# A change to a kernel

A Trainium2 kernel in raw Bass. Each change is traced through the code before it is run; then its result is given, and at the end why.

## The inputs

From the reference program:

~~~python
kernel_name = 'mk_gps_d1_gnn_r8_17e58e'
~~~

The reference program's inputs, by name, type and shape:

~~~text
x: float32 [1250, 512]
src: int32 [21250]
dst: int32 [21250]
edge_weight: float32 [21250]
L0_gnn_Wm: float32 [512, 256]
L0_gnn_bm: float32 [256]
L0_gnn_W1: float32 [512, 128]
L0_gnn_b1: float32 [128]
L0_gnn_gamma: float32 [128]
L0_gnn_beta: float32 [128]
L0_gnn_W2: float32 [128, 512]
L0_gnn_b2: float32 [512]
L0_mix_Wq: float32 [512, 512]
L0_mix_bq: float32 [512]
L0_mix_Wk: float32 [512, 512]
L0_mix_bk: float32 [512]
L0_mix_Wv: float32 [512, 512]
L0_mix_bv: float32 [512]
L0_mix_Wp: float32 [512, 512]
L0_mix_bp: float32 [512]
L0_ffn_Ws: float32 [512, 8]
L0_ffn_bs: float32 [8]
L0_ffn_W1: float32 [8, 512, 256]
L0_ffn_b1: float32 [8, 256]
L0_ffn_W2: float32 [8, 256, 512]
L0_ffn_b2: float32 [8, 512]
~~~

## The kernel

This version passes the check below. Parts that the changes do not touch are left out, as marked.

~~~python
from contextlib import ExitStack
import numpy as np
import concourse.bass as bass
import concourse.mybir as mybir
F32 = mybir.dt.float32
I32 = mybir.dt.int32
F16 = mybir.dt.float16
BF16 = mybir.dt.bfloat16
F32R = mybir.dt.float32r
ALU = mybir.AluOpType
ACT = mybir.ActivationFunctionType
X = mybir.AxisListType.X
N, D, NE = 1250, 512, 21250
TP, NT = 125, 10
KD = D // 128
H, DH = 8, 64
MD, GH = D // 2, D // 4
E, F = 8, 256
KF = F // 128
EC = NE // TP
CH = 128
NC = (N + E * (CH - 1)) // CH
# ... lines 23 to 25 left out
R_P, R_RS, R_NM = D, D + 1, D + 2
LN_EPS = 1e-5
WIN = 250
NW = N // WIN
AW = WIN + 1
NB = NT * NW
LC = 20
NL = -(-EC // LC)
NBH = NB // 2
NCH = (NE + NB * (CH - 1)) // CH + 1
# ... lines 36 to 44 stand in the diff
PB, DB, LEAD = 4, 4, 3
WB0, WBANKS, IDLE_IN, IDLE_OUT = 2, 4, 6, 7
TRASH, SPARE = NB * AW, 4
HALF = 112
MOE_UP = 12
RUN_UP = 22
DT = 6
CONSTS, CW = {}, 0
for _n, _w in (("ident", 128), ("ones", 128), ("cols", WIN), ("buck", NB), ("chunks", 2), ("trash", 1),
               ("tag", NT), ("prefer", NT * E), ("chunk", NC * E), ("eps", 1)):
# ... lines 55 to 57 left out
for _n, _w in (("before", 128), ("buck", 2 * NB), ("cols", WIN), ("ones", TP)):
# ... lines 59 to 76 left out
PAIRS = NCH // 2
BATCHES = [(0, 1), (1, 2), (2, 4)] + [(i, min(i + PB, PAIRS)) for i in range(4, PAIRS, PB)]
LOTS = [(i * LC, min(i * LC + LC, EC)) for i in range(NL)]
MARKED = (3, 6, 8, 9)
def build(nc, x, edge_src, edge_dst, edge_w, consts, halves, biases, small, fold, wqkv, wp, bvt, w1f, w2f, b2f, out):
    with ExitStack() as ctx:
        def sb(name, shape, dt=F32):
            return ctx.enter_context(nc.sbuf_tensor(name, shape, dt))
        def sem(name):
            return ctx.enter_context(nc.semaphore(name))
        slots = nc.dram_tensor("slots", [SLOTS, RW], F32).ap()
# ... lines 88 to 96 left out
        def const(name):
            a, w = CONSTS[name]
            return cst[:, a:a + w]
        def half(name):
            a, w = HALVES[name]
            return hlf[:, a:a + w]
# ... lines 103 to 108 left out
        ident, ones = const("ident"), const("ones")
        ones_row, zero_col = half("ones")[0:1, :], half("before")[0:1, 0:1]
        base = (nc.sbuf_usable_end - 4 * REGION) // 32 * 32
        def place(name, col, shape, dt=F32):
            return nc.alloc_sbuf_tensor_at(name, shape, dt, offset=base + 4 * col)
# ... lines 114 to 128 left out
        E0 = 34264
        hot = place("hot", E0, [TP, NL, NB, LC], F16)
        record = place("record", E0 + 4504, [TP, EC, RW])
        s_hi = place("s_hi", E0 + 4848, [TP, EC], I32)
        slot_i = place("slot_i", E0 + 5024, [TP, EC], I32)
        row_i = place("row_i", E0 + 5200, [TP, EC], I32)
        lot_tmp = place("lot_tmp", E0 + 5376, [TP, LC])
        bucket = place("bucket", E0 + 5400, [TP, NL * LC], F16)
        src_i = place("src_i", E0 + 5496, [TP, EC], I32)
        dst_i = place("dst_i", E0 + 5672, [TP, EC], I32)
        d_hi = place("d_hi", E0 + 5848, [TP, EC], I32)
# ... lines 140 to 159 stand in the diff
        hidc = place("hidc", 26064, [128, 2, WIN])
        hid = place("hid", 26568, [TP, 2, 2, GH])
        hidT = place("hidT", 27080, [128, 2, WIN])
        upd = place("upd", 27584, [TP, 2, D])
        x2T = place("x2T", 28608, [128, 2, KD, TP])
        w1_sb = [place("w1a", 36568, [128, KD // 2, E * F]), place("w1b", 20480, [128, KD // 2, E * F])]
        w2_hi = place("w2_hi", 0, [128, KF, E * D], F32R)
        w2_raw = place("w2_raw", 8192, [128, KF, E * D])
        w2_lo = place("w2_lo", 8192, [128, KF, E * D], F32R)
        b2_sb = place("b2_sb", 16384, [128, E * D])
        row_hot = place("row_hot", 25136, [TP, NT, CH], F16)
# ... lines 171 to 173 left out
        hT = place("hT", 26376, [128, 2, KF, CH])
        hT_hi = place("hT_hi", 26888, [128, 2, KF, CH], F32R)
        hT_lo = place("hT_lo", 27400, [128, 2, KF, CH], F32R)
# ... lines 177 to 182 left out
        xsT = place("xsT", 30680, [128, 2, KD, CH])
# ... lines 184 to 188 left out
        std = sb("std", [TP, NT])
        rstd = sb("rstd", [TP, NT])
        nmr = sb("nmr", [TP, NT])
        x_sum = sb("x_sum", [TP, 3, NT - DT])
        factors = sb("factors", [TP, NT, 4])
        hmax = sb("hmax", [TP, 2, H])
        hsum = sb("hsum", [TP, 2, H])
        hrec = sb("hrec", [TP, 2, H])
        ctxd = sb("ctxd", [128, 4, 130])
        rden = sb("rden", [TP, 2, 2, 2])
# ... lines 199 to 206 stand in the diff
        rs = sb("rs", [TP, NT])
        rse = sb("rse", [TP, NT])
        rinv = sb("rinv", [TP, NT])
        valid = sb("valid", [TP, NT])
        oh16 = sb("oh16", [TP, NT, E], F16)
        best = sb("best", [TP, NT])
        lmax = sb("lmax", [TP, NT])
        psm = sb("psm", [TP, NT])
        cnt_i = sb("cnt_i", [TP, 2, E], I32)
        cnt = sb("cnt", [TP, 4, E])
# ... lines 217 to 226 left out
        bank = [banks[:, i, :] for i in range(8)]
        def ctx_at(k):
            return bank[7][:, k * 129:(k + 1) * 129] if k < 3 else bank[2][:, 0:129]
        def num_at(t, half):
            return bank[((3, 2), (4, 7))[t % 2][half]][0:TP, 0:260].rearrange("p (k n) -> p k n", k=2)
        def turn_at(n):
            return bank[n % 3]
        def hid_at(w):
            return bank[3 + w][:, 0:WIN]
# ... lines 236 to 239 left out
        def piece(a, i):
            half = E * D // 2
            return a[:, i // 2, i % 2 * half:(i % 2 + 1) * half]
# ... lines 243 to 256 left out
        zeros_set, top_col, top_row, top_val, top_bc, top_sb, w_exp = (
            sem("zeros_set"), sem("top_col"), sem("top_row"), sem("top_val"), sem("top_bc"), sem("top_sb"), sem("w_exp"))
# ... lines 259 to 261 left out
        pick_ok, lot_ok = sem("pick_ok"), sem("lot_ok")
# ... lines 263 to 273 left out
        num_ps, num_used, ao_ok, aoT_ps, aoT_ok, mix_ps, mix_ok = (
            sem("num_ps"), sem("num_used"), sem("ao_ok"), sem("aoT_ps"), sem("aoT_ok"), sem("mix_ps"), sem("mix_ok"))
        key_ok, sort_hot, sort_ps, table_ok, part_ok, rest_ok, col_ok, one_ok, batch_ok, chunk_ps, win_ok = (
            sem("key_ok"), sem("sort_hot"), sem("sort_ps"), sem("table_ok"), sem("part_ok"), sem("rest_ok"),
            sem("col_ok"), sem("one_ok"), sem("batch_ok"), sem("chunk_ps"), sem("win_ok"))
# ... lines 279 to 309 left out
        def _(sp):
            def edges(v):
                return v.rearrange("(p c) -> p c", p=TP)
            split(sp, lambda a, b: src_i[a:b], lambda a, b: edges(edge_src)[a:b], ld_edge)
            split(sp, lambda a, b: dst_i[a:b], lambda a, b: edges(edge_dst)[a:b], ld_edge)
            split(sp, lambda a, b: wraw[a:b], lambda a, b: edges(edge_w)[a:b], ld_w)
            sp.dma_start(hlf[:, :], halves).then_inc(ld_half, 16)
            sp.dma_start(cst[:, :], consts).then_inc(ld_const, 16)
            sp.wait_ge(zeros_set, 1)
            slots_v = slots.rearrange("(p a n) k -> p a (n k)", p=128, a=6)
            sp.dma_start(slots_v, zeros[:, :].unsqueeze(1).to_broadcast([128, 6, 72])).then_inc(slot_zero, 16)
            xv = x.rearrange("(t p) d -> p t d", p=TP)
            for h in range(2):
                t0 = 5 * h
                split(sp, lambda a, b: rec[a:b, t0:t0 + 5, :], lambda a, b: xv[a:b, t0:t0 + 5, :], ld_x[h])
            for i in range(3):
                a = i * D
                sp.dma_start(w_raw[:, :, a:a + D], wqkv[:, :, a:a + D]).then_inc(ld_wm[i], 16)
                if i == 0:
                    sp.dma_start(fld[:, :], fold).then_inc(ld_fold, 16)
            sp.dma_start(bia[:, 0:BIAS1], biases[0:BIAS1].partition_broadcast(128)).then_inc(ld_bias, 16)
            sp.dma_start(wp_raw[:, :, :], wp).then_inc(ld_wp, 16)
            sp.dma_start(bv_col[:, :], bvt).then_inc(ld_wp, 16)
            sp.dma_start(bia[:, BIAS1:BIAS2], biases[BIAS1:BIAS2].partition_broadcast(128)).then_inc(ld_bias2, 16)
            sp.dma_start(sml[:, :], small).then_inc(ld_small, 16)
# ... lines 335 to 341 stand in the diff
                sp.dma_start(piece(w2_raw, i), piece(w2f, i)).then_inc(ld_w2k[i], 16)
            sp.dma_start(w1_sb[1][:, :, :], w1f[:, KD // 2:KD, :]).then_inc(ld_w1, 16)
            sp.dma_start(b2_sb[:, :], b2f.partition_broadcast(128)).then_inc(ld_b2, 16)
            for t in range(NT):
                sp.wait_ge(x1_ok, t + 1)
                split(sp, lambda a, b: x1_rows[t * TP + a:t * TP + b, 0:D], lambda a, b: rec[a:b, t, :], x1_st)
            sp.wait_ge(fac_ok, 1)
            sp.dma_start(x1_rows.rearrange("(t p) n -> p t n", p=TP)[:, :, D:W_ROW],
                         factors[:, :, :]).then_inc(fac_st, 16)
        @block.gpsimd
        def _(pool):
            pool.memset(zeros[:, :], 0.0).then_inc(zeros_set, 1)
            pool.wait_ge(slot_zero, 16)
            pool.wait_ge(w_exp, 1)
            pool.wait_ge(key_ok, 1)
            for i, (a, b) in enumerate(LOTS):
                if a < P0:
                    pool.wait_ge(lot_ok, i + 1)
                for c in range(a, min(b, P0)):
                    pool.indirect_dma_start(slots, bass.IndirectOffsetOnAxis(ap=row_i[:, c:c + 1], axis=0),
                                            record[:, c, :], None).then_inc(slot_st, 16)
# ... lines 363 to 383 left out
        def _(pe):
# ... lines 385 to 388 left out
            for i in range(NL):
                pe.wait_ge(hot_ok, next(n for n, m in enumerate(MARKED) if i < m) + 1)
                for h in range(2):
                    mm = pe.matmul(bank[1 + h][:, 0:NBH * LC], half("before")[0:TP, :],
# ... lines 393 to 398 left out
            pe.matmul(bank[3][0:TP, 256:256 + NB], ident[:, TP:TP + 1].to_broadcast([128, TP]), upto[:, :],
                      start=True, stop=True).then_inc(total_ps, 1)
            pe.wait_ge(ld_fold, 16)
            for m in range(KD):
                for k in range(2):
                    mm = pe.matmul(bank[(5, 7)[m // 2]][:, m % 2 * MD:(m % 2 + 1) * MD].rearrange("p (a n) -> p a n", a=2),
                                   wmt[:, k, m * 128:(m + 1) * 128], w1g[:, :, k, :],
                                   start=(k == 0 and m % 2 == 0), stop=(k == 1), skip_group_check=True)
            mm.then_inc(fold_ps, 1)
            pe.wait_ge(top_sb, 1)
            for k in range(2):
                mm = pe.matmul(bank[4][0:TP, 0:MD].rearrange("p (a n) -> p a n", a=2),
                               bm_col[:, k:k + 1].to_broadcast([128, TP]), w1g[:, :, k, :],
# ... lines 412 to 444 left out
            def context(t):
# ... lines 446 to 454 left out
                for k in range(KD):
                    kk = k_sb[:, r, k * 128:(k + 1) * 128]
                    first, last = t == 0 and k == 0, t == NT - 1
                    mm = pe.matmul(ctx_at(k), kk, v_sb[:, r, k, :], start=first or (t == 0 and k == 3), stop=last,
                                   skip_group_check=True)
# ... lines 460 to 469 left out
            def bias_row(k):
                return pe.matmul(bank[6][0:TP, :], bv_col[:, k:k + 1].to_broadcast([128, TP]), wp_raw[:, k, :],
# ... lines 472 to 500 left out
            def mix_out(t):
# ... lines 502 to 508 left out
                split_product(bank[t % 2][0:TP, :],
                              [((xT_hi[:, t % 2, k, :], xT_lo[:, t % 2, k, :]),
                                (wp_hi[:, k, :], wp_lo[:, k, :])) for k in range(KD)]).then_inc(mix_ps, 1)
            attend(0)
            attend(1)
            bias_row(2)
            bias_row(3).then_inc(row_ps, 1)
            ao_turn(0)
            for t in range(NT):
                if t + 2 < NT:
                    attend(t + 2)
                if t + 1 < NT:
                    ao_turn(t + 1)
                mix_out(t)
            pe.wait_ge(num_used, NT)
# ... lines 524 to 533 stand in the diff
            in_bank = [pe.alloc_register(f"in_bank{i}") for i in range(BATCH)]
            new_bank = [pe.alloc_register(f"new_bank{i}") for i in range(BATCH)]
            def read_at(regs, row, c):
                h = 0 if c + BATCH <= TP else 1
                n = min(BATCH, NCH - c)
                pe.load(regs[0:n], at_i[row + h:row + h + 1, c - h * HALF:c - h * HALF + n])
            read_at(new_bank, 2, 0)
            for c in range(NCH):
                if c % BATCH == 0:
                    read_at(in_bank, 0, c)
# ... lines 544 to 550 left out
                pe.matmul(banks[0:TP, bass.ds(b_new, 1), AW + 1:AW + 2], ones_row, zero_col, start=True, stop=False,
                          skip_group_check=True)
# ... lines 553 to 555 left out
                for i in range(WT):
                    mm = pe.matmul(banks[0:TP, bass.ds(b_in, 1), 0:AW], s_hot[:, n % DB, i, p, :, c % 2],
                                   d_hot[:, n % DB, p, :, c % 2], start=False, stop=(i == WT - 1), skip_group_check=True)
# ... lines 559 to 569 left out
            def inward(t):
                for w in range(NW):
                    pe.matmul(hid_at(w), msg[:, t, GH:MD], adjw[:, t, w, 0:WIN], start=(t == 0),
                              stop=False, skip_group_check=True)
            pe.wait_ge(mix_ok, NT)
            pe.wait_ge(win_ok, NCH)
# ... lines 576 to 581 left out
            def outward(w, half_):
                for j in range(5 * half_, 5 * half_ + 5):
                    mm = pe.matmul(hid_at(w), msg[:, j, 0:GH], adjT[:, j, w * WIN:(w + 1) * WIN], start=False,
                                   stop=(j == NT - 1), skip_group_check=True)
# ... lines 586 to 615 left out
            def route(t):
                pe.wait_ge(x2T_ok, t + 1)
                pe.wait_ge(hidT_ok, min(t // 2 + 3, NW))
                for k in range(KD):
                    mm = pe.matmul(bank[1][0:TP, 256 + t * E:256 + (t + 1) * E], x2T[:, t % 2, k, :], ws[:, k, :],
                                   start=(k == 0), stop=(k == KD - 1), skip_group_check=True)
# ... lines 622 to 643 left out
            for t in range(NT):
                n = NT - t
                mm = pe.matmul(bank[7][0:TP, (t + 1) * E:(NT + 1) * E].rearrange("p (a e) -> p a e", a=n),
                               half("ones")[0:TP, :], oh16[:, t:t + 1, :].to_broadcast([TP, n, E]), start=(t == 0),
                               stop=False, skip_group_check=True)
            mm = pe.matmul(bank[7][0:TP, 0:NT * E], half("before")[0:TP, 0:TP], oh16[:, :, :].rearrange("p t e -> p (t e)"),
                           start=False, stop=True, skip_group_check=True)
# ... lines 651 to 655 left out
            for _ in range(MOE_UP):
                pe.matmul(bank[5][:, 0:WIN], ident, const("cols"), start=True, stop=True)
            def xs_turn(c):
# ... lines 659 to 661 left out
                for k in range(KD):
                    mm = pe.transpose(bank[7 * (c % 2)][:, k * CH:(k + 1) * CH], xs[:, c % 2, k * 128:(k + 1) * 128], ident)
# ... lines 664 to 674 left out
            def h_turn(c):
# ... lines 676 to 678 left out
                for f in range(KF):
                    mm = pe.transpose(bank[2][:, f * CH:(f + 1) * CH], h_sb[:, c % 2, f * 128:(f + 1) * 128], ident)
# ... lines 681 to 705 left out
        def _(dve):
            steps = [0]
            def own_step(ins):
                ins.then_inc(v_step, 1)
                steps[0] += 1
                dve.wait_ge(v_step, steps[0])
            dve.wait_ge(ld_edge, 64)
            dve.tensor_scalar(s_hi[:, :], src_i[:, :], float(DIV), None, ALU.mult)
            own_step(dve.tensor_scalar(d_hi[:, :], dst_i[:, :], float(DIV), None, ALU.mult))
            dve.tensor_scalar(s_hi[:, :], s_hi[:, :], 17, None, ALU.logical_shift_right)
            own_step(dve.tensor_scalar(d_hi[:, :], d_hi[:, :], 18, None, ALU.logical_shift_right))
            dve.scalar_tensor_tensor(bucket[:, 0:EC], s_hi[:, :], float(NW), d_hi[:, :], ALU.mult, ALU.add)
            dve.memset(bucket[:, EC:NL * LC], -1.0)
# ... lines 719 to 722 left out
            for i, b in enumerate(MARKED):
                a = MARKED[i - 1] if i else 0
                for n in range(a, b):
                    shape = [TP, NB, LC // 2, 2]
                    last = dve.tensor_tensor(hot[:, n, :, :].rearrange("p b (c j) -> p b c j", j=2),
                                             bucket[:, n * LC:n * LC + LC].rearrange("p (c j) -> p c j", j=2).unsqueeze(1)
                                             .to_broadcast(shape),
                                             half("buck")[0:TP, :].rearrange("p (b j) -> p b j", j=2).unsqueeze(2)
                                             .to_broadcast(shape), ALU.is_equal)
                last.then_inc(hot_ok, 1)
                if i == 0:
                    dve.wait_ge(top_row, 1)
                    own_step(dve.tensor_reduce(top[0:1, 1:2], bank[3][0:1, 0:TP], X, ALU.max))
                    dve.tensor_scalar(top[0:1, 2:3], top[0:1, 1:2], 0.0, -1.0, ALU.max, ALU.mult).then_inc(top_val, 1)
            dve.scalar_tensor_tensor(s_lo[:, :], s_hi[:, :], -float(TP), src_i[:, :], ALU.mult, ALU.add)
            own_step(dve.scalar_tensor_tensor(record[:, :, 0], d_hi[:, :], -float(WIN), dst_i[:, :], ALU.mult, ALU.add))
            dve.scalar_tensor_tensor(record[:, :, 0], s_lo[:, :], float(KEY), record[:, :, 0], ALU.mult,
# ... lines 740 to 749 left out
            own_step(dve.tensor_scalar(pr_i[:, 0, :], bank[3][0:TP, 256:256 + NB], float(CH - 1), None, ALU.add))
            own_step(dve.tensor_scalar(pr_i[:, 1, :], pr_i[:, 0, :], CH.bit_length() - 1, None,
# ... lines 752 to 754 left out
            own_step(dve.tensor_tensor(prs[:, 2, :], prs[:, 1, :], prs[:, 0, :], ALU.subtract))
            dve.wait_ge(count_ok, 1)
            own_step(dve.scalar_tensor_tensor(level[:, :], prs[:, 2, :], float(CH), upto[0:TP, :], ALU.mult, ALU.add))
            def pick(i):
                a, b = LOTS[i]
# ... lines 760 to 762 left out
                own_step(dve.tensor_tensor_scan(flat, flat, marks, 0.0, ALU.max, ALU.add))
                own_step(dve.tensor_copy(level[:, :], run[:, :, LC - 1]))
                own_step(dve.scalar_tensor_tensor(flat, flat, -1.0, marks, ALU.add, ALU.mult))
                with nc.allow_low_precision(reason="whole numbers below SLOTS, one of them not zero"):
                    dve.tensor_reduce(slot_i[:, a:b], run[:, :, 0:b - a].rearrange("p b c -> p c b"), X,
                                      ALU.add).then_inc(pick_ok, 1)
                dve.wait_ge(pick_ok, i + 1)
            def finish_lot(i):
                a, b = LOTS[i]
                own_step(dve.tensor_scalar(s_hi[:, a:b], slot_i[:, a:b], CH.bit_length() - 1, None,
                                           ALU.logical_shift_right))
# ... lines 774 to 779 stand in the diff
                dve.bn_stats(stat[:, t, :], rec[:, t, 0:D]).then_inc(stat_ok, 1)
            pick(0)
            finish_lot(0)
            for t in range(DT):
                norm_stats(t)
            def chunk_tables():
                ends = prs[:, 1:2, :].to_broadcast([TP, 2, NB])
                chunks = const("chunks")[0:TP, :].unsqueeze(2).to_broadcast([TP, 2, NB])
                dve.tensor_tensor(of_b[:, 1, :, :], ends, chunks, ALU.is_le)
                dve.tensor_tensor(of_b[:, 2, :, :], ends, chunks, ALU.is_equal)
                own_step(dve.scalar_tensor_tensor(of_b[:, 3, :, :], ends, -1.0, chunks, ALU.add, ALU.is_equal))
                own_step(dve.tensor_reduce(of_c[:, 1:4, :], of_b[:, 1:4, :, :], X, ALU.add))
                dve.tensor_copy(bank_i[:, 0, :], of_c[:, 1, :])
                dve.tensor_scalar(of_c[:, 4, :], of_c[:, 1, :], float(NB - 1), float(AW), ALU.min, ALU.mult)
# ... lines 794 to 796 left out
                own_step(dve.tensor_scalar(of_c[:, 0, :], bank_i[:, 1, :], float(WB0), None, ALU.add))
                dve.scalar_tensor_tensor(of_b[:, 0, 0, 0:2], of_c[:, 0, :], -float(IDLE_IN), of_c[:, 2, :], ALU.add, ALU.mult)
                dve.scalar_tensor_tensor(of_b[:, 0, 0, 2:4], of_c[:, 0, :], -float(IDLE_OUT), of_c[:, 3, :], ALU.add, ALU.mult)
                own_step(dve.scalar_tensor_tensor(of_b[:, 0, 0, 4:6], of_c[:, 4, :], const("trash")[0:TP, :], of_c[:, 3, :],
                                                  ALU.subtract, ALU.mult))
                dve.tensor_scalar(of_c[:, 1, :], of_b[:, 0, 0, 0:2], float(IDLE_IN), None, ALU.add)
                dve.tensor_scalar(of_c[:, 2, :], of_b[:, 0, 0, 2:4], float(IDLE_OUT), None, ALU.add)
                own_step(dve.tensor_scalar(of_c[:, 3, :], of_b[:, 0, 0, 4:6], const("trash")[0:TP, :], None, ALU.add))
# ... lines 805 to 808 left out
            def low_part(i):
                dve.wait_ge(w_hi_ok, i + 1)
                a = i * D
                dve.tensor_tensor(w_lo[:, :, a:a + D], w_raw[:, :, a:a + D], w_hi[:, :, a:a + D],
                                  ALU.subtract).then_inc(w_lo_ok, 1)
# ... lines 814 to 816 left out
            dve.scalar_tensor_tensor(nmr[:, :], mv[:, :, 0], -1.0, rstd[:, :], ALU.mult, ALU.mult).then_inc(rstd_ok, 1)
            def xT_split(t):
                dve.wait_ge(xT_ok, t + 1)
                dve.tensor_tensor(xT_lo[:, t % 2, :, :], bank[0][:, 0:KD * TP].rearrange("p (k n) -> p k n", k=KD),
                                  xT_hi[:, t % 2, :, :], ALU.subtract).then_inc(xT_lo_ok, 1)
# ... lines 822 to 826 left out
            for i in range(2):
                dve.wait_ge(fold_hi, i + 1)
                dve.tensor_tensor(w_lo[:, 2 * i:2 * i + 2, WN:WP], bank[(5, 7)[i]][:, :].rearrange("p (k n) -> p k n", k=2),
                                  w_hi[:, 2 * i:2 * i + 2, WN:WP], ALU.subtract).then_inc(fold_ok, 1)
            own_step(dve.memset(v_sb[:, :, :, 128:129], 1.0))
            dve.wait_ge(ld_bias, 16)
            for t in range(NT):
# ... lines 834 to 844 left out
                if t + 1 < NT:
                    xT_split(t + 1)
                if t == 1:
                    own_step(dve.memset(ctxd[:, :, :], 0.0))
                    dve.engine_nop().then_inc(ctxd_zero, 1)
                if t < 2:
                    pick(t + 1)
                    finish_lot(t + 1)
                elif t == 2:
                    chunk_tables()
# ... lines 855 to 860 stand in the diff
                own_step(dve.reciprocal(hrec[:, :, :], hsum[:, :, :]))
                for i in range(2):
                    last = dve.tensor_tensor(heads[i], heads[i], hrec[:, i, :].unsqueeze(2).to_broadcast([TP, H, DH]),
                                             ALU.mult)
                last.then_inc(soft_ok, 1)
            dve.wait_ge(wp_hi_ok, 1)
            for k in range(KD):
                dve.tensor_tensor(wp_lo[:, k, :], wp_raw[:, k, :], wp_hi[:, k, :], ALU.subtract).then_inc(wp_lo_ok, 1)
            dve.wait_ge(ctx_ps, NT)
            ctx_copies(dve.tensor_copy, 0).then_inc(ctx_ok, 1)
            dve.wait_ge(own_ps, 1)
            dve.tensor_copy(at_i[:, 0:TP], bank[5][0:8, 0:TP]).then_inc(at_ok, 1)
            def aoT_split(t):
                dve.wait_ge(aoT_ok, t + 1)
                dve.tensor_tensor(xT_lo[:, t % 2, :, :], bank[5 + t % 2][:, 0:KD * TP].rearrange("p (k n) -> p k n", k=KD),
                                  xT_hi[:, t % 2, :, :], ALU.subtract).then_inc(aoT_lo_ok, 1)
            def attend(t):
# ... lines 878 to 880 left out
                for hf in range(2):
                    last = dve.reciprocal(rden[:, hf, :, :], num_at(t, hf)[:, :, 128:130])
                own_step(last)
                for hf in range(2):
                    last = dve.tensor_tensor(
                        ao[:, t % 2, hf * 256:(hf + 1) * 256].rearrange("p (k h d) -> p k h d", k=2, h=2),
                        num_at(t, hf)[:, :, 0:128].rearrange("p k (h d) -> p k h d", h=2),
                        rden[:, hf, :, :].unsqueeze(3).to_broadcast([TP, 2, 2, DH]), ALU.mult)
                last.then_inc(num_used, 1)
                dve.wait_ge(num_used, t + 1)
                dve.tensor_tensor(ao[:, t % 2, :], ao[:, t % 2, :], q_sb[:, t, :], ALU.add).then_inc(ao_ok, 1)
            def mix_add(t):
                dve.wait_ge(mix_ps, t + 1)
# ... lines 894 to 897 left out
                    dve.wait_ge(row_ps, 1)
                    dve.wait_ge(ld_bias2, 16)
                    dve.tensor_tensor(bias("p"), bias("p"), bank[6][0:TP, :], ALU.add).then_inc(row_ok, 1)
                if t >= 1:
                    aoT_split(t - 1)
                if t >= 2:
                    mix_add(t - 2)
            aoT_split(NT - 1)
            dve.wait_ge(num_ps, NT)
            dve.wait_ge(m_ps, NT)
# ... lines 908 to 927 stand in the diff
            own_step(dve.tensor_copy(key_i[:, 0, :], table[:, 0, :]))
            own_step(dve.tensor_scalar(key_i[:, 1, :], key_i[:, 0, :], KEY.bit_length() - 1, None, ALU.logical_shift_right))
            dve.tensor_copy(parts[:, 0, :], key_i[:, 1, :])
            dve.scalar_tensor_tensor(parts[:, 1, :], key_i[:, 1, :], -float(KEY), table[:, 0, :], ALU.mult, ALU.add)
            dve.wait_ge(part_ok, 1)
            own_step(dve.tensor_tensor(rest[:, :], table[:, 1, :], parts[:, 2, :], ALU.subtract))
            dve.engine_nop().then_inc(rest_ok, 1)
            dve.wait_ge(col_ok, 1)
            for n, (p0, p1) in enumerate(BATCHES):
                k, r = p1 - p0, n % DB
                def values(i):
                    return parts[:, i, 2 * p0:2 * p1].rearrange("p (a j) -> p a j", j=2).unsqueeze(2)
                if n >= 2:
                    dve.wait_ge(batch_ok, n - 1)
                dve.tensor_tensor(s_one[:, n % 2, 0:k, :, :], col_2[:, 0:TP, :].unsqueeze(1).to_broadcast([128, k, TP, 2]),
                                  values(0).to_broadcast([128, k, TP, 2]), ALU.is_equal).then_inc(one_ok, 1)
                if n >= DB:
                    dve.wait_ge(chunk_ps, 2 * BATCHES[n - DB][1])
                dve.tensor_tensor(d_hot[:, r, 0:k, 0:WIN, :], col_2[:, :, :].unsqueeze(1).to_broadcast([128, k, WIN, 2]),
                                  values(1).to_broadcast([128, k, WIN, 2]), ALU.is_equal)
                if n == 0:
                    dve.wait_ge(part_ok, 2)
                    own_step(dve.tensor_tensor(parts[:, 4, :], rest[:, :], parts[:, 3, :], ALU.subtract))
                dve.wait_ge(one_ok, n + 1)
                for i in range(WT):
                    last = dve.tensor_tensor(s_hot[:, r, i, 0:k, :, :], s_one[:, n % 2, 0:k, :, :],
                                             values(2 + i).to_broadcast([128, k, TP, 2]), ALU.mult)
                last.then_inc(batch_ok, 1)
# ... lines 956 to 959 left out
            dve.wait_ge(win_ok, NCH)
            own_step(dve.tensor_reduce(rs[:, :], adjw[:, :, :, WIN], X, ALU.add))
# ... lines 962 to 972 left out
            def scale_adj(t):
                a = adjw[:, t, :, 0:WIN]
                dve.tensor_scalar(a, a, rinv[:, t:t + 1], None, ALU.mult).then_inc(odd_ok, 1)
# ... lines 976 to 982 left out
            def hid_var(w):
                dve.wait_ge(hn_ps, w + 1)
                for i in range(2):
                    last = dve.bn_stats(stat[:, 2 * w + i, :], bank[0][0:TP, i * GH:(i + 1) * GH])
                own_step(last)
                for i in range(2):
                    last = dve.bn_aggr(mv[:, 2 * w + i, :], stat[:, 2 * w + i, :])
                last.then_inc(hvar_ok, 1)
            def hid_norm(w):
# ... lines 992 to 995 left out
                for i in range(2):
                    t = 2 * w + i
                    last = dve.tensor_scalar(hid[:, w % 2, i, :], bank[0][0:TP, i * GH:(i + 1) * GH], mv[:, t, 0:1],
                                             rstd[:, t:t + 1], ALU.subtract, ALU.mult)
                last.then_inc(hn_ok, 1)
# ... lines 1001 to 1005 left out
            def x1_norm(t):
# ... lines 1007 to 1015 left out
                dve.tensor_scalar(xn[:, t % 2, :], rec[:, t, :], mv[:, t, 0:1], None, ALU.subtract).then_inc(x2_ok, 1)
# ... lines 1017 to 1032 left out
            own_step(dve.scalar_tensor_tensor(factors[:, :, 2], mv[:, :, 0], -1.0, rstd[:, :], ALU.mult, ALU.mult))
            def over_e(a):
                return a.unsqueeze(2).to_broadcast([TP, NT, E])
            dve.wait_ge(log_ps, NT)
            own_step(dve.tensor_tensor(logit[:, :, :], bank[1][0:TP, 256:256 + NT * E].rearrange("p (t e) -> p t e", t=NT),
                                       over_e(rstd[:, :]), ALU.mult))
            own_step(dve.tensor_tensor(logit[:, :, :], logit[:, :, :],
                                       bias("s").unsqueeze(1).to_broadcast([TP, NT, E]), ALU.add))
            own_step(dve.tensor_reduce(lmax[:, :], logit[:, :, :], X, ALU.max))
            dve.tensor_tensor(eq[:, :, :], logit[:, :, :], over_e(lmax[:, :]), ALU.is_equal)
            own_step(dve.tensor_tensor(logit[:, :, :], logit[:, :, :], over_e(lmax[:, :]), ALU.subtract))
            prefer = const("prefer")[0:TP, :].rearrange("p (t e) -> p t e", t=NT)
            dve.memset(cnt[:, 2, :], 0.0).then_inc(log_ok, 1)
            own_step(dve.tensor_tensor(eq[:, :, :], eq[:, :, :], prefer, ALU.mult))
            own_step(dve.tensor_reduce(best[:, :], eq[:, :, :], X, ALU.max))
            dve.tensor_tensor(oh16[:, :, :], prefer, over_e(best[:, :]), ALU.is_equal).then_inc(oh_ok, 1)
            dve.tensor_tensor(oh[:, :, :], prefer, over_e(best[:, :]), ALU.is_equal)
# ... lines 1050 to 1053 left out
            own_step(dve.tensor_scalar(cnt_i[:, 0, :], bank[7][0:TP, NT * E:(NT + 1) * E], float(CH - 1), None, ALU.add))
            own_step(dve.tensor_scalar(cnt_i[:, 1, :], cnt_i[:, 0, :], CH.bit_length() - 1, None,
# ... lines 1056 to 1058 left out
            own_step(dve.tensor_tensor(cnt[:, 3, :], cnt[:, 1, :], cnt[:, 0, :], ALU.subtract))
            own_step(dve.tensor_scalar(cnt[:, 3, :], cnt[:, 3, :], float(CH), None, ALU.mult))
            own_step(dve.tensor_tensor(eq[:, :, :], bank[7][0:TP, 0:NT * E].rearrange("p (t e) -> p t e", t=NT),
                                       cnt[:, 3:4, :].to_broadcast([TP, NT, E]), ALU.add))
            own_step(dve.tensor_tensor(eq[:, :, :], eq[:, :, :], oh[:, :, :], ALU.mult))
            own_step(dve.tensor_reduce(best[:, :], eq[:, :, :], X, ALU.add))
            own_step(dve.tensor_copy(pos_i[:, :], best[:, :]))
            dve.tensor_scalar(rc_i[:, 0, :], pos_i[:, :], CH - 1, None, ALU.bitwise_and)
            own_step(dve.tensor_scalar(rc_i[:, 1, :], pos_i[:, :], CH.bit_length() - 1, None, ALU.logical_shift_right))
            dve.tensor_copy(posf[:, 1, :], rc_i[:, 1, :])
            own_step(dve.tensor_copy(row_2[:, :, :], rc_i[:, 0, :].unsqueeze(2).to_broadcast([TP, NT, 2])))
            shape = [TP, NT, CH // 2, 2]
            dve.tensor_tensor(row_hot[:, :, :].rearrange("p t (c j) -> p t c j", j=2),
                              half("cols")[0:TP, 0:CH].rearrange("p (c j) -> p c j", j=2).unsqueeze(1).to_broadcast(shape),
                              row_2[:, :, :].unsqueeze(2).to_broadcast(shape), ALU.is_equal)
            own_step(dve.tensor_tensor(chunk_hot[:, :, :], const("cols")[0:TP, 0:NC].unsqueeze(1).to_broadcast([TP, NT, NC]),
                                       posf[:, 1, :].unsqueeze(2).to_broadcast([TP, NT, NC]), ALU.is_equal))
            dve.tensor_tensor(chunk_tag[:, :, :], chunk_hot[:, :, :],
                              const("tag")[0:TP, :].unsqueeze(2).to_broadcast([TP, NT, NC]), ALU.mult).then_inc(tab_ok, 1)
            own_step(dve.tensor_tensor(own[:, :, :], cnt[0:1, 1:2, :].to_broadcast([1, NC, E]),
                                       const("chunk")[0:1, :].rearrange("p (c e) -> p c e", c=NC), ALU.is_le))
            own_step(dve.tensor_reduce(ownf[:, :], own[:, :, :], X, ALU.add))
            dve.tensor_scalar(own_i[:, :], ownf[:, :], float(E - 1), None, ALU.min).then_inc(exp_of, 1)
            dve.wait_ge(ctab_ps, 1)
            own_step(dve.tensor_scalar(idf[:, :], bank[6][:, 0:NC], -1.0, float(PADID), ALU.mult, ALU.add))
            dve.tensor_copy(out_i[:, :], idf[:, :])
            dve.tensor_scalar(get_i[:, :], idf[:, :], float(N - 1), None, ALU.min).then_inc(id_ok, 1)
# ... lines 1086 to 1090 left out
            def finish(c):
# ... lines 1092 to 1098 left out
                dve.scalar_tensor_tensor(o_sb[:, c % 2, :], y_sb[:, c % 2, :],
                                         rec_c[:, c % RING, R_P:R_P + 1], rec_c[:, c % RING, 0:D], ALU.mult, ALU.add).then_inc(o_ok, 1)
            def hT_split(c):
                dve.wait_ge(hT_hi_ok, c + 1)
                dve.tensor_tensor(hT_lo[:, c % 2, :, :], hT[:, c % 2, :, :], hT_hi[:, c % 2, :, :],
                                  ALU.subtract).then_inc(hT_lo_ok, 1)
            for i in range(4):
                dve.wait_ge(w2_hi_ok, i + 1)
                dve.tensor_tensor(piece(w2_lo, i), piece(w2_raw, i), piece(w2_hi, i),
                                  ALU.subtract).then_inc(w2_lo_ok, 1)
# ... lines 1109 to 1118 left out
        def _(act):
            act.wait_ge(ld_x[1], 32)
            for t in range(DT, NT):
                last = act.activation(q_sb[:, t, :], rec[:, t, 0:D], ACT.Copy, accum_out=x_sum[:, 0, t - DT:t - DT + 1])
            last.then_inc(sum_ok, 1)
            act.wait_ge(sum_ok, 1)
            act.activation(mv[:, DT:NT, 0], x_sum[:, 0, :], ACT.Copy, scale=1.0 / D)
            act.activation(x_sum[:, 1, :], x_sum[:, 0, :], ACT.Copy, scale=-1.0 / D).then_inc(sum_ok, 1)
            act.wait_ge(sum_ok, 2)
            for t in range(DT, NT):
                last = act.activation(q_sb[:, t - DT, :], rec[:, t, 0:D], ACT.Square, bias=x_sum[:, 1, t - DT:t - DT + 1],
                                      accum_out=x_sum[:, 2, t - DT:t - DT + 1])
            last.then_inc(sum_ok, 1)
            act.wait_ge(sum_ok, 3)
            act.activation(mv[:, DT:NT, 1], x_sum[:, 2, :], ACT.Copy, scale=1.0 / D).then_inc(var_ok, 1)
            act.wait_ge(ld_w, 32)
            act.wait_ge(top_sb, 1)
            act.activation(record[:, :, 1], wraw[:, :], ACT.Exp, bias=top[:, 3:4]).then_inc(w_exp, 1)
            def high_part(i):
                act.wait_ge(ld_wm[i], 16)
                a = i * D
                act.activation(w_hi[:, :, a:a + D], w_raw[:, :, a:a + D], ACT.Copy).then_inc(w_hi_ok, 1)
            high_part(0)
            act.activation(std[:, 0:1], const("eps")[0:TP, :], ACT.Sqrt).then_inc(sum_ok, 1)
            act.wait_ge(sum_ok, 4)
            act.wait_ge(var_ok, DT + 1)
            act.activation(std[:, :], mv[:, :, 1], ACT.Sqrt, bias=const("eps")[0:TP, :]).then_inc(std_ok, 1)
# ... lines 1146 to 1153 left out
            def x_copy(t):
# ... lines 1155 to 1157 left out
                act.activation(xT_hi[:, t % 2, :, :],
                               bank[0][:, 0:KD * TP].rearrange("p (k n) -> p k n", k=KD), ACT.Copy).then_inc(xT_ok, 1)
            def q_copy(t):
# ... lines 1161 to 1163 left out
                act.activation(qT[:, :, t * TP:(t + 1) * TP],
                               bank[1][:, 0:KD * TP].rearrange("p (k n) -> p k n", k=KD), ACT.Copy).then_inc(qT_ok, 1)
# ... lines 1166 to 1169 left out
            for i in range(2):
                act.activation(w_hi[:, 2 * i:2 * i + 2, WN:WP], bank[(5, 7)[i]][:, :].rearrange("p (k n) -> p k n", k=2),
                               ACT.Copy).then_inc(fold_hi, 1)
            for t in range(NT):
                if t + 1 < NT:
                    x_copy(t + 1)
                for i, a in enumerate((q_sb[:, t, :], k_sb[:, t % 2, :])):
                    act.wait_ge(top_ok, 2 * t + i + 1)
                    for h in range(H):
                        ah = a[:, h * DH:(h + 1) * DH]
                        last = act.activation(ah, ah, ACT.Exp, bias=hmax[:, i, h:h + 1], accum_out=hsum[:, i, h:h + 1])
                    last.then_inc(exp_ok, 1)
                    if i == 0 and t + 2 < NT:
                        norm(t + 2)
                if t == NT - 2:
                    act.wait_ge(ld_wp, 32)
                    act.wait_ge(pick_ok, 5)
                    act.activation(wp_hi[:, :, :], wp_raw[:, :, :], ACT.Copy).then_inc(wp_hi_ok, 1)
                act.wait_ge(v_ps, t + 1)
                if t >= 2:
                    act.wait_ge(ctx_ps, t - 1)
                act.activation(v_sb[:, t % 2, :, 0:128], bank[5][0:TP, :].rearrange("p (k n) -> p k n", k=KD),
                               ACT.Copy).then_inc(v_ok, 1)
                if t >= 1:
                    q_copy(t - 1)
            q_copy(NT - 1)
            act.wait_ge(ctx_ps, NT)
# ... lines 1197 to 1202 stand in the diff
                    act.wait_ge(mix_ps, t - 1)
                act.activation(xT_hi[:, t % 2, :, :],
# ... lines 1205 to 1212 stand in the diff
            act.activation(parts[:, 3, :], rest[:, :], ACT.Copy).then_inc(part_ok, 1)
            act.wait_ge(mix_ok, NT)
            from_bank = [act.alloc_register(f"from_bank{i}") for i in range(BATCH)]
            to_win = [act.alloc_register(f"to_win{i}") for i in range(BATCH)]
            def read_at(regs, row, c):
                h = 0 if c + BATCH <= TP else 1
                n = min(BATCH, NCH - c)
                act.load(regs[0:n], at_i[row + h:row + h + 1, c - h * HALF:c - h * HALF + n])
            read_at(from_bank, 4, 0)
            for c in range(NCH):
# ... lines 1223 to 1231 left out
                act.activation(adj[:, bass.ds(w, AW)].unsqueeze(1), banks[0:TP, bass.ds(b_out, 1), 0:AW], ACT.Copy
                               ).then_inc(win_ok, 1)
            def scale_adj(t):
                a = adjw[:, t, :, 0:WIN]
                act.activation(a, a, ACT.Copy, scale=rinv[:, t:t + 1]).then_inc(even_ok, 1)
            def turn_copy(n):
# ... lines 1238 to 1240 left out
                act.activation(adjT[:, lo:hi, t * TP:(t + 1) * TP],
                               turn_at(n)[0:TP, 0:(hi - lo) * TP].rearrange("p (j n) -> p j n", j=hi - lo),
                               ACT.Copy).then_inc(turn_a, 1)
# ... lines 1244 to 1257 left out
            def hid_std(w):
                act.wait_ge(hvar_ok, w + 1)
                act.activation(std[:, 2 * w:2 * w + 2], mv[:, 2 * w:2 * w + 2, 1], ACT.Sqrt,
                               bias=const("eps")[0:TP, :]).then_inc(hstd_ok, 1)
            def hid_relu(w):
# ... lines 1263 to 1265 left out
                act.activation(hidT[:, w % 2, :], bank[1][:, 0:WIN], ACT.Relu, bias=little("beta"),
# ... lines 1267 to 1270 left out
            def x2_copy(t):
# ... lines 1272 to 1274 left out
                act.activation(x2T[:, t % 2, :, :],
                               x2_at(t)[:, 0:KD * TP].rearrange("p (k n) -> p k n", k=KD), ACT.Copy).then_inc(x2T_ok, 1)
            def w2_high(i):
                act.wait_ge(ld_w2k[i], 16)
                act.activation(piece(w2_hi, i), piece(w2_raw, i), ACT.Copy).then_inc(w2_hi_ok, 1)
# ... lines 1280 to 1292 left out
            act.activation(std[:, :], mv[:, :, 1], ACT.Sqrt, bias=const("eps")[0:TP, :]).then_inc(std2_ok, 1)
# ... lines 1294 to 1302 left out
            def xs_copy(c):
# ... lines 1304 to 1306 left out
                act.activation(xsT[:, c % 2, :, :], bank[7 * (c % 2)][:, :].rearrange("p (k n) -> p k n", k=KD),
                               ACT.Copy).then_inc(xsT_ok, 1)
            def gelu(c):
# ... lines 1310 to 1313 left out
                for f in range(KF):
                    b1 = little("b1").rearrange("p (f e) -> p f e", f=KF)
                    act.activation(hT[:, c % 2, f, :], bank[2][:, f * CH:(f + 1) * CH], ACT.Gelu,
                                   bias=b1[:, f, bass.ds(e, 1)]).then_inc(gelu_ok, 1)
                act.wait_ge(gelu_ok, 2 * c + 2)
                act.activation(hT_hi[:, c % 2, :, :], hT[:, c % 2, :, :], ACT.Copy).then_inc(hT_hi_ok, 1)
            for i in range(1, 4):
                w2_high(i)
            act.activation(std[:, 0:1], const("eps")[0:TP, :], ACT.Gelu)
# ... lines 1323 to 1334 left out
def constants():
# ... lines 1336 to 1342 left out
    put("cols", np.arange(WIN)[None, :])
# ... lines 1344 to 1351 left out
def half_constants():
# ... lines 1353 to 1359 left out
    put("cols", np.arange(WIN)[None, :])
    put("buck", np.repeat(np.arange(NB), 2)[None, :])
    return c
def kernel(x, src, dst, edge_weight, L0_gnn_Wm, L0_gnn_bm, L0_gnn_W1, L0_gnn_b1, L0_gnn_gamma, L0_gnn_beta,
# ... lines 1364 to 1369 left out
    def rows_first(w):
        return arr(w).reshape(-1, 128, w.shape[-1]).transpose(1, 0, 2)
# ... lines 1372 to 1389 left out
    args = {k: nc.dram_tensor(f"in_{k}", v.shape, mybir.dt.from_np(v.dtype), kind="ExternalInput").ap()
# ... lines 1391 to 1395 left out
~~~

## The check

Each version is built for the chip and then run in the instruction-level simulator with its race detector on. The run must end, and the outputs must be finite and agree with the reference within bounds. A version can fail by a data race, a semaphore race, a deadlock, NaN or inf, wrong values, a read of memory that it has not written, or a refusal by the build. The simulator fills memory that was never written with NaN and refuses most reads of bytes that still belong to an earlier tile.

## Change 1, to the kernel above

~~~diff
--- before.py
+++ after.py
@@ -36,9 +36,9 @@
 SLOTS = NCH * CH
 RW = 2
 KEY = 256
-PCOLS = 40
+PCOLS = 50
 P0 = EC - PCOLS
-RS = 4
+RS, VT = 4, 5
 DIV = 1049
 BATCH = 16
 WT = 3
@@ -140,20 +140,24 @@
         wraw = place("wraw", E0 + 6496, [TP, EC])
         run = place("run", E0 + 5496, [TP, NB, LC])
         of_b = place("of_b", 31200, [TP, 4, 2, NB])
+        at_2 = place("at_2", E0 + 5496, [TP, 2, PCOLS], BF16)
+        sort_v = place("sort_v", E0 + 5560, [TP, VT, PCOLS], BF16)
+        sort_r = place("sort_r", E0 + 5720, [TP, PCOLS])
         upto = place("upto", E0 + 6672, [128, NB])
         level = place("level", E0 + 6728, [TP, NB])
         zeros = place("zeros", E0 + 6784, [128, 72])
         adj = place("adj", 0, [TP, (NB + SPARE) * AW])
         adjw = adj[:, 0:NB * AW].rearrange("p (t w n) -> p t w n", t=NT, w=NW)
         adjT = place("adjT", 13560, [TP, NT, N])
-        chunk_1h = place("chunk_1h", 13568, [TP, RS, RW, NCH])
-        row_1h = place("row_1h", 15296, [TP, RS, 128])
+        col_2 = place("col_2", 13312, [128, WIN, 2], BF16)
+        chunk_1h = place("chunk_1h", 13568, [TP, RS, NCH, 2], BF16)
+        row_one = place("row_one", 14432, [TP, 2, CH, 2], BF16)
+        row_1h = place("row_1h", 14688, [TP, RS, VT, CH, 2], BF16)
         got = place("got", 32216, [128, NCH, RW])
         table = place("table", 32648, [128, RW, NCH])
         key_i = place("key_i", 33080, [128, 2, NCH], I32)
         rest = place("rest", 33512, [128, NCH])
         parts = place("parts", 33728, [128, 2 + WT, NCH], BF16)
-        col_2 = place("col_2", 15808, [128, WIN, 2], BF16)
         d_hot = place("d_hot", 16064, [128, DB, PB, AW, 2], BF16)
         s_one = place("s_one", 20088, [128, 2, PB, TP, 2], BF16)
         s_hot = place("s_hot", 21088, [128, DB, WT, PB, TP, 2], BF16)
@@ -199,8 +203,6 @@
         pr_i = sb("pr_i", [TP, 2, NB], I32)
         prs = sb("prs", [TP, 3, NB])
         s_lo = sb("s_lo", [TP, EC])
-        at_row = sb("at_row", [TP, PCOLS])
-        at_chunk = sb("at_chunk", [TP, PCOLS])
         of_c = sb("of_c", [TP, 5, 2])
         bank_i = sb("bank_i", [TP, 2, 2], I32)
         at_i = sb("at_i", [8, 128], I32)
@@ -335,7 +337,7 @@
             sp.wait_ge(mix_ps, NT)
             sp.wait_ge(slot_st, 16 * P0)
             sp.dma_start(got[:, :, :], slots.rearrange("(p c) k -> p c k", p=128)).then_inc(ld_got, 16)
-            sp.wait_ge(sort_hot, PCOLS)
+            sp.wait_ge(sort_hot, PCOLS // 2)
             sp.dma_start(w1_sb[0][:, :, :], w1f[:, 0:KD // 2, :]).then_inc(ld_w1, 16)
             sp.wait_ge(hid_ps, NW)
             for i in range(4):
@@ -524,10 +526,16 @@
             pe.wait_ge(aoT_lo_ok, NT)
             pe.wait_ge(row_ok, 1)
             pe.wait_ge(mix_ok, NT)
-            for j in range(PCOLS):
-                pe.wait_ge(sort_hot, j + 1)
-                pe.matmul(bank[1][:, 0:RW * NCH].rearrange("p (k c) -> p k c", k=RW), row_1h[:, j % RS, :],
-                          chunk_1h[:, j % RS, :, :], start=(j == 0), stop=(j == PCOLS - 1)).then_inc(sort_ps, 1)
+            pe.wait_ge(col_ok, 1)
+            for n in range(PCOLS // 2):
+                pe.wait_ge(sort_hot, n + 1)
+                for j in range(2):
+                    for v in range(VT):
+                        k = 0 if v < 2 else 1
+                        mm = pe.matmul(bank[1][:, k * NCH:(k + 1) * NCH], row_1h[:, n % RS, v, :, j], chunk_1h[:, n % RS, :, j],
+                                       start=(n == 0 and j == 0 and v == 0), stop=(n == PCOLS // 2 - 1 and j == 1 and v in (1, VT - 1)),
+                                       skip_group_check=True)
+                mm.then_inc(sort_ps, 1)
             pe.wait_ge(slot_st, 16 * P0)
             for _ in range(RUN_UP):
                 pe.matmul(bank[0][:, 0:WIN], ident, const("cols"), start=True, stop=True)
@@ -774,6 +782,17 @@
                 own_step(dve.tensor_scalar(lot_tmp[:, 0:b - a], s_hi[:, a:b], -float(SLOTS - 1), None, ALU.mult))
                 dve.scalar_tensor_tensor(row_i[:, a:b], slot_i[:, a:b], float(NCH), lot_tmp[:, 0:b - a], ALU.mult,
                                          ALU.add).then_inc(lot_ok, 1)
+            def sort_values():
+                dve.wait_ge(lot_ok, len(LOTS))
+                dve.wait_ge(w_exp, 1)
+                dve.tensor_copy(at_2[:, 1, :], s_hi[:, P0:EC])
+                dve.scalar_tensor_tensor(at_2[:, 0, :], s_hi[:, P0:EC], -float(CH), slot_i[:, P0:EC], ALU.mult, ALU.add)
+                dve.tensor_scalar(sort_v[:, 0, :], s_lo[:, P0:EC], float(KEY), None, ALU.mult)
+                dve.scalar_tensor_tensor(sort_v[:, 1, :], s_lo[:, P0:EC], -float(KEY), record[:, P0:EC, 0], ALU.mult, ALU.add)
+                own_step(dve.tensor_copy(sort_v[:, 2, :], record[:, P0:EC, 1]))
+                own_step(dve.tensor_tensor(sort_r[:, :], record[:, P0:EC, 1], sort_v[:, 2, :], ALU.subtract))
+                own_step(dve.tensor_copy(sort_v[:, 3, :], sort_r[:, :]))
+                own_step(dve.tensor_tensor(sort_v[:, 4, :], sort_r[:, :], sort_v[:, 3, :], ALU.subtract))
             def norm_stats(t):
                 if t % 5 == 0:
                     dve.wait_ge(ld_x[t // 5], 32)
@@ -855,6 +874,8 @@
                 elif t < len(LOTS):
                     pick(t)
                     finish_lot(t)
+                else:
+                    sort_values()
                 dve.wait_ge(m_ps, t + 1)
                 dve.tensor_tensor(msg[:, t, :], bank[6][0:TP, 0:MD], bias("m"), ALU.add).then_inc(m_ok, 1)
                 dve.wait_ge(exp_ok, 2 * t + 2)
@@ -908,20 +929,22 @@
             mix_add(NT - 2)
             mix_add(NT - 1)
             dve.wait_ge(num_used, NT)
-            dve.tensor_copy(at_chunk[:, :], s_hi[:, P0:EC])
-            own_step(dve.scalar_tensor_tensor(at_row[:, :], s_hi[:, P0:EC], -float(CH), slot_i[:, P0:EC], ALU.mult,
-                                              ALU.add))
-            for j in range(PCOLS):
-                if j >= RS:
-                    dve.wait_ge(sort_ps, j - RS + 1)
-                dve.tensor_scalar(row_1h[:, j % RS, :], const("cols")[0:TP, 0:CH], at_row[:, j:j + 1], None, ALU.is_equal)
-                for i in range(RW):
-                    last = dve.tensor_scalar(chunk_1h[:, j % RS, i, :], const("cols")[0:TP, 0:NCH], at_chunk[:, j:j + 1],
-                                             record[:, P0 + j, i:i + 1], ALU.is_equal, ALU.mult)
-                last.then_inc(sort_hot, 1)
+            dve.wait_ge(col_ok, 1)
+            for n in range(PCOLS // 2):
+                def of_pair(a, w):
+                    return a[:, 2 * n:2 * n + 2].unsqueeze(1).to_broadcast([TP, w, 2])
+                if n >= 2:
+                    dve.wait_ge(sort_hot, n - 1)
+                own_step(dve.tensor_tensor(row_one[:, n % 2, :, :], col_2[0:TP, 0:CH, :], of_pair(at_2[:, 0, :], CH), ALU.is_equal))
+                if n >= RS:
+                    dve.wait_ge(sort_ps, n - RS + 1)
+                dve.tensor_tensor(chunk_1h[:, n % RS, :, :], col_2[0:TP, 0:NCH, :], of_pair(at_2[:, 1, :], NCH), ALU.is_equal)
+                shape = [TP, VT, CH, 2]
+                dve.tensor_tensor(row_1h[:, n % RS, :, :, :], row_one[:, n % 2, :, :].unsqueeze(1).to_broadcast(shape),
+                                  sort_v[:, :, 2 * n:2 * n + 2].unsqueeze(2).to_broadcast(shape), ALU.mult).then_inc(sort_hot, 1)
+            dve.wait_ge(sort_ps, PCOLS // 2)
             dve.memset(d_hot[:, :, :, WIN, :], 1.0)
             dve.wait_ge(ld_got, 16)
-            dve.wait_ge(sort_ps, PCOLS)
             own_step(dve.tensor_tensor(table[:, :, :], got[:, :, :].rearrange("p c k -> p k c"),
                                        bank[1][:, 0:RW * NCH].rearrange("p (k c) -> p k c", k=RW), ALU.add))
             dve.engine_nop().then_inc(table_ok, 1)
@@ -1197,6 +1220,7 @@
             act.wait_ge(ctxd_zero, 1)
             ctx_copies(lambda dst, src: act.activation(dst, src, ACT.Copy), 1).then_inc(ctx_ok1, 1)
             act.wait_ge(m_ps, NT)
+            act.activation(col_2[:, :, :], half("cols").unsqueeze(2).to_broadcast([128, WIN, 2]), ACT.Copy).then_inc(col_ok, 1)
             for t in range(NT):
                 act.wait_ge(aoT_ps, t + 1)
                 if t >= 2:
@@ -1205,8 +1229,6 @@
                                bank[5 + t % 2][:, 0:KD * TP].rearrange("p (k n) -> p k n", k=KD),
                                ACT.Copy).then_inc(aoT_ok, 1)
             act.wait_ge(at_ok, 1)
-            act.wait_ge(mix_ps, NT)
-            act.activation(col_2[:, :, :], half("cols").unsqueeze(2).to_broadcast([128, WIN, 2]), ACT.Copy).then_inc(col_ok, 1)
             act.wait_ge(table_ok, 1)
             act.activation(parts[:, 2, :], table[:, 1, :], ACT.Copy).then_inc(part_ok, 1)
             act.wait_ge(rest_ok, 1)
~~~

### Trace

1. The diff in order.
 - Constants: PCOLS 40 to 50, VT = 5, so P0 is 170 − 50 = 120.
 - New placed tensors at_2, sort_v and sort_r over `run`. `col_2` moves from 15808 to 13312. chunk_1h and row_1h become bf16 and change shape; row_one is new.
 - at_row and at_chunk are removed.
 - sp waits for sort_hot at PCOLS // 2.
 - PE: 25 trips of 10 matmuls into bank 1, with a new wait on col_ok.
 - DVE: sort_values() at t = 9, pairwise one-hot building, and the sort_ps wait moved ahead of the d_hot memset.
 - ACT: the col_2 copy moves ahead of the aoT loop and drops its mix_ps wait.

2. Sizes. NB = 10·5 = 50, AW = 251. NCH = (21250 + 50·127)//128 + 1 = 215 + 1 = 216. EC = 170, LC = 20, NL = 9. PAIRS = 108.

3. PCOLS. The lots below P0 = 120 are lots 0 to 5, with a = 0 to 100, all whole. Pool issues 120 scatters, and both waits use `16 * P0`. The other 50 columns make 25 pairs, an even count. The counts agree.

4. Tensors over `run`. `run` holds 50·20 = 1000 words from E0+5496. at_2 takes 50 words from 5496, sort_v 125 from 5560, sort_r 50 from 5720. They stay inside `run` and apart from each other. Could a pick still use `run`? Lots 0 to 8 are picked by t = 8, and `dve.wait_ge(pick_ok, i + 1)` closes each pick; sort_values comes at t = 9. wraw starts at E0+6496, beyond them. The w1a load covers E0+2304 onward, but sp holds it until sort_hot is 25, after the last DVE product has read sort_v. This closes.

5. Values in sort_values. `dve.wait_ge(w_exp, 1)` covers record[..., 1], and lot_ok covers s_hi and slot_i. Rows to 127, chunks to 215, s_lo·256 with s_lo at most 124, and the remainder at most 249 are exact in bf16. The weight is split into three bf16 parts, each dependent step behind own_step. PE takes v = 0, 1 into k = 0 and v = 2, 3, 4 into k = 1, which sums back to key and weight. No loss is visible.

6. PE flags. Only n = 0, j = 0, v = 0 has start. The Trainium skill's PSUM page states that such a matmul clears the written bits of the whole bank on the quadrants written, and later flagless matmuls overwrite where the bit is clear. Columns 216 to 431 of bank 1 are therefore overwritten first by v = 2, then accumulated. `pe.wait_ge(mix_ok, NT)` stands before bank 1 is reused. Both operands are bf16. This closes.

7. Rings in the sort.
 - n = 2 reuses row_one[0] after sort_hot ≥ 1, the product of n = 0.
 - n = 4 reuses slot 0 after sort_ps ≥ 1, which trip 0's last matmul raises.
 - n = 24 waits for sort_ps 21, trip 20.
 - own_step orders row_one before its product, and chunk_1h precedes the increment on the DVE queue, which the skill calls strict FIFO.

8. Words of the new sort buffers. chunk_1h: 4·216·2 bf16 = 864 words, 13568 to 14432. row_one: 256 words to 14688. row_1h: 4·5·128·2 bf16 = 2560 words, 14688 to 17248. d_hot starts at 16064, so row_1h overlaps it. The d_hot memset now follows `dve.wait_ge(sort_ps, PCOLS // 2)`, so PE has read every row_1h by then. This overlap is closed.

9. Words of col_2. WIN·2 = 500 bf16 = 250 words, 13312 to 13562. adj has (50 + 4)·251 = 13554 words from 0. Question: is the shared range 13312 to 13554 ever written while col_2 is live? The spare windows start at 12550, 12801, 13052 and 13303; the fourth covers 13303 to 13554, nearly all of col_2. The old col_2 at 15808 lay outside adj.

10. Writers of adj while the batches run: `act.activation(adj[:, bass.ds(w, AW)]..., banks[0:TP, ...])` with win_ok, once per chunk. w comes from `of_c[:, 3, :]`, equal to of_c[4] (a bucket's window) where of_b[3] marks the bucket's last chunk, and `const("trash")` otherwise. With 21250 edges over 50 buckets, about 425 each or about four chunks, most chunks go to trash. The trash constant is a per-partition column, partition p standing for chunks p and p + HALF = 112, and SPARE is 4, which divides 112. The line filling it is left out; the sizing of adj by SPARE windows points to a rotation over four windows. If so, non-final chunks with index 3 modulo 4 write words 13303 to 13554.

11. Readers of col_2 in that period: every batch reads `col_2[:, 0:TP, :]` into s_one and `col_2[:, :, :]` into d_hot, through the last of the 108 pairs. DVE's waits there include batch_ok (n − 1) and chunk_ps of batch n − DB; no printed one names win_ok until `dve.wait_ge(win_ok, NCH)` after the loop. chunk_ps comes from PE, and ACT's copy of chunk c follows PE. At n = 5, DVE needs only chunk_ps 2·BATCHES[1][1] = 4, i.e. chunks 0 to 3 multiplied, while ACT's copy of chunk 3 may be running. Nothing orders the two.

12. Could lines 1223 to 1231 make ACT wait until all batches are built? The window banks number WBANKS = 4 for 50 buckets, so PE must have ACT's drains to go on, and DVE needs PE's chunk_ps to refill its four-deep ring. Early copies must therefore precede late col_2 reads. On a late batch col_2 would also hold copied PSUM values, giving wrong one-hots; the unordered pair is met first.

13. The earlier col_2 write by ACT. It now follows m_ps NT and ctx_ps NT, but precedes the mix products. Whether an attention buffer still lies at 13312 depends on placements in lines 114 to 128, left out. It stays open. ACT reads `half("cols")`, loaded at the start, and a bf16 SBUF output is legal.

14. Weighing. The sort arithmetic, its rings and the d_hot overlap all close. The place that does not close is col_2 inside adj's fourth spare window: ACT's trash copies would write it while DVE's batches read it, with no wait between. The one unseen premise is that trash uses all four spares, which the allocation strongly suggests. The forecast is an unordered access to the same SBUF bytes, with wrong values as its consequence.

Verdict before the run: it fails with a data race (chance of passing: 12 in 100).

### Result

The version read memory that it had not written, or went out of bounds.

~~~text
RuntimeError: Attempt to read data for sbuf tensor col_2_84 (id: 48) accessed memory that's potentially conflicting with
  - adj_82 (line 113, 
~~~

## Trying a fix

Steps 9 to 14 found it: `col_2_84` at 13312 shares words with `adj_82`, which ends at 13554. The simulator refused the read rather than reporting a race. The message is cut inside the `adj_82` entry. `col_2` needs 250 words that stay free through the batches.

~~~diff
--- before.py
+++ after.py
@@ -150,5 +150,5 @@
         adjw = adj[:, 0:NB * AW].rearrange("p (t w n) -> p t w n", t=NT, w=NW)
         adjT = place("adjT", 13560, [TP, NT, N])
-        col_2 = place("col_2", 13312, [128, WIN, 2], BF16)
+        col_2 = place("col_2", E0 + 6496, [128, WIN, 2], BF16)
         chunk_1h = place("chunk_1h", 13568, [TP, RS, NCH, 2], BF16)
         row_one = place("row_one", 14432, [TP, 2, CH, 2], BF16)
~~~

The new range, E0+6496 to E0+6746, covers only wraw, upto and part of level, and ends before zeros. The w1a load ends at E0+6400. The last pick uses level at t = 8, before the t = 9 work that ACT awaits, so the early copy is ordered behind it. The remaining risks are a left-out placement in that tail, likely small because level lived there until t = 8, and a second fault hidden in the new sort. Chance of passing: 82 in 100.

The patched version passed the check.

The run confirms that `col_2` works at `E0 + 6496`; the patched version was not run on a chip. The patch cures the fault: `adj` no longer shares words with `col_2`, and the early copy and the pairwise sort both stay. It adds no wait and gives up no printed part. The forecast's order behind the last `level` use rests partly on left-out lines, among them those that raise `top_ok`.

## Why change 1 failed

The check states the deciding rule: the simulator "refuses most reads of bytes that still belong to an earlier tile". Before the change `col_2` held words 15808 to 16058, past the end of `adj` and short of `d_hot`, so window copies could not reach it.

On a chip (not run) a copy into the shared words would replace the column numbers and spoil later one-hots. Which trash copies land there depends on the left-out `trash` constant.

The trace in hindsight. Steps 9 to 12 found the right place. The class was wrong: step 14 forecast a race and did not weigh the other stated rule, that the simulator refuses most reads of bytes held by another tile. Step 12 itself argued that early `adj` copies must precede late `col_2` reads. On such an ordered pair no race is needed for the refusal, and its closing claim that the unordered pair "is met first" had no support.

Step 13 left the early `col_2` write at 13312 open. The patched version still makes that write early, but at `E0 + 6496`, so its pass does not settle whether an attention buffer lies at the old address. Step 8's `d_hot` overlap remains in the patched version, closed by the same wait.

To carry over. When a hand-placed tensor moves, add up the full extent of each neighbour, spare windows included, against its new range. If two names share bytes and the second writes bytes that the first then reads without having rewritten them, expect the ownership refusal in this simulator as well as a possible race.
